# A change to a kernel

A Trainium2 kernel in raw Bass. Each change is traced through the code before it is run; then its result is given, and at the end why.

## The inputs

From the reference program:

~~~python
kernel_name = 'mk_seq_preln_d1_jaxref_r8_5d24b1'
~~~

The reference program's inputs, by name, type and shape:

~~~text
L0_attn_hidden_states: float32 [2, 1024, 128]
L0_attn_queries: float32 [128, 128]
L0_ffn_ln1_w: float32 [128]
L0_ffn_ln2_w: float32 [128]
L0_ffn_wqkv: float32 [192, 128]
L0_ffn_wo: float32 [128, 128]
L0_ffn_gate_w: float32 [8, 128]
L0_ffn_w13: float32 [8, 512, 128]
L0_ffn_w2: float32 [8, 128, 256]
~~~

## The kernel

This version passes the check below. Parts that the changes do not touch are left out, as marked.

~~~python
import concourse.bass as bass
from concourse import mybir
from contextlib import ExitStack
P = 128
B, S, HID = 2, 1024, 128
NH, NKV, HD = 16, 4, 8
REP = NH // NKV
E, FFN = 8, 256
EPS = 1e-5
T = S // P
C2 = 512
NC_ = S // C2
TC = C2 // P
NG = B * NKV
QK0, RQ0, K0, RK0, V0 = 0, 128, 256, 288, 320
WQK = 352
# ... lines 17 to 25 left out
STREAM = [("s", u) for u in S_UNITS]
# ... lines 27 to 84 left out
def build_program(nc, x_in, queries, ln1, ln2, wqk, wo_t, gate_t, w13_t, w2_t,
                  cos_q, sin_q, cos_k, sin_k, out):
    F, FR, BF = mybir.dt.float32, mybir.dt.float32r, mybir.dt.bfloat16
    ALU, ACT, AX = mybir.AluOpType, mybir.ActivationFunctionType, mybir.AxisListType
    ctx = ExitStack()
    with ctx:
        def sb(name, shape, dt=F, scope=ctx):
# ... lines 92 to 99 stand in the diff
        y = sb("y", [P, B * T, HID])
        otok = sb("otok", [P, T, NG, 32])
        w13h, w13l = sb("w13h", [P, E, 2 * FFN], FR), sb("w13l", [P, E, 2 * FFN], FR)
        w2h, w2l = sb("w2h", [P, E, 2, HID], FR), sb("w2l", [P, E, 2, HID], FR)
        qmat = sb("qmat", [P, HID])
        ln1c, ln2c = sb("ln1c", [P, 1]), sb("ln2c", [P, 1])
        wqk_sb = sb("wqk_sb", [P, WQK])
        wo_sb = sb("wo_sb", [P, HID])
        gate_sb = sb("gate_sb", [P, E])
        ident = sb("ident", [P, P])
# ... lines 110 to 119 stand in the diff
        mx2 = sb("mx2", [P, TC, REP])
        neg = sb("neg", [P, NC_, REP, 2, TC])
        m_rows = [sb(f"m_rows{c}", [32, P]) for c in range(NC_)]
        o_sb = [sb(f"o_sb{c}", [P, C2]) for c in range(NC_)]
        o_rec = [sb(f"o_rec{c}", [P, TC, REP]) for c in range(NC_)]
        s_ab = ExitStack()
# ... lines 126 to 147 stand in the diff
        s_c = ExitStack()
        h2h, h2l = sb("h2h", [P, B * S], FR, s_c), sb("h2l", [P, B * S], FR, s_c)
        ot = [sb(f"ot{b}", [P, S], F, s_c) for b in range(B)]
        h2 = sb("h2", [P, B * T, HID], F, s_c)
        h2t = sb("h2t", [P, B * S], F, s_c)
# ... lines 153 to 165 left out
        bank = [ctx.enter_context(nc.psum_tensor(f"bank{i}", [P, C2], F)) for i in range(2)]
        pair = [ctx.enter_context(nc.psum_tensor(f"pair{i}", [P, 2, C2], F)) for i in range(2)]
        obank = [ctx.enter_context(nc.psum_tensor(f"obank{i}", [P, C2], F)) for i in range(2)]
        BK = [bank[0][:, :], bank[1][:, :], pair[0][:, 0, :], pair[0][:, 1, :],
              pair[1][:, 0, :], pair[1][:, 1, :], obank[0][:, :], obank[1][:, :]]
        ld_x = [sem(f"ld_x{b}") for b in range(B)]
        ld_w = sem("ld_w")
        ld_rope = sem("ld_rope")
        ld_moe = sem("ld_moe")
# ... lines 175 to 181 stand in the diff
        a_tr = sem("a_tr")
        a_ht = sem("a_ht")
# ... lines 184 to 196 stand in the diff
        s_ready, s_free = sem("s_ready"), sem("s_free")
        m_neg = sem("m_neg")
        n_hi, n_mx = sem("n_hi"), sem("n_mx")
        n_rc = sem("n_rc")
        ld_m = [[sem(f"ld_m{c}{i}") for i in range(2)] for c in range(NC_)]
# ... lines 202 to 208 left out
        c_var, c_rms = sem("c_var"), sem("c_rms")
# ... lines 210 to 220 left out
        d_o, d_tr = sem("d_o"), sem("d_tr")
        d_acc = sem("d_acc")
        st = sem("st")
# ... lines 224 to 233 stand in the diff
        @block.sync
        def _(sp):
            sp.dma_start(x[:, 0:T, :], x_v[0]).then_inc(ld_x[0], 16)
            for dst, src in ((qmat[:, :], queries), (ln1c[:, :], ln1), (ln2c[:, :], ln2),
                             (wqk_sb[:, :], wqk), (wo_sb[:, :], wo_t), (gate_sb[:, :], gate_t)):
                sp.dma_start(dst, src).then_inc(ld_w, 16)
            sp.dma_start(x[:, T:2 * T, :], x_v[1]).then_inc(ld_x[1], 16)
            for dst, src in ((cq, cos_q), (sq, sin_q), (ck, cos_k), (sk, sin_k)):
                sp.dma_start(dst[:, :], src).then_inc(ld_rope, 16)
# ... lines 243 to 283 stand in the diff
                sp.wait_ge(s_free, idx(n, T0) + 1 if c == 0 else idx(n + 1, T1) + 1)
                for r in range(REP):
                    j = r % 2
                    sp.dma_start(
                        tq_stk[par][r // 2][64 * j + 32:64 * j + 34, C2 * c:C2 * (c + 1)].bitcast(F)
                        .rearrange("p (i n) -> p i n", i=TC),
                        m_rows[c][8 * r:8 * (r + 1), :]).then_inc(ld_m[c][par], 16)
            def period(n, par, s_next=True, t_next=True, m_next=True):
                load_m(n, 1, par)
                if s_next:
                    sp.wait_ge(s_ready, idx(n, NE - 1) + 1)
                    load_s(n + 2, par)
                if t_next:
                    sp.wait_ge(pv_done, NS * n)
# ... lines 298 to 307 stand in the diff
                period(1 + 2 * it, 1)
                period(2 + 2 * it, 0)
            period(5, 1)
            period(6, 0, s_next=False)
            period(7, 1, s_next=False, t_next=False, m_next=False)
            def gate_store(b):
                sp.wait_ge(c_gc, 2 * (b + 1))
                sp.dma_start(g_scr[:, S * b:S * (b + 1)], gate_wt[b][:, :]).then_inc(gw_st, 16)
                sp.wait_ge(gw_st, 16 * (b + 1))
            def chunk(ch, first=False):
                for e in range(E):
                    if not (first and e < 4):
                        sp.wait_ge(d_sw, 2 * E * ch + 2 * (e - 4) + 2)
                    sp.dma_start(wbc[e % 4][:, :], g_scr[e:e + 1, bass.ds(C2 * ch, C2)]
                                 .broadcast_to([P, C2])).then_inc(ld_b[e % 4], 16)
                    if e == 5 and not first:
                        result(ch - 1)
            def result(ch):
                sp.wait_ge(d_acc, ch + 1)
                sp.dma_start(out_v[bass.ds(TC * ch, TC), :, :].rearrange("t p d -> p t d"),
                             x[:, bass.ds(TC * ch, TC), :]).then_inc(st, 16)
            gate_store(0)
            sp.wait_ge(pv_done, NS * NG)
# ... lines 331 to 335 left out
            result(B * NC_ - 1)
            sp.wait_ge(st, 16 * B * NC_)
        @block.gpsimd
        def _(pool):
            pool.memset(ident[:, :], 0.0).then_inc(cst, 1)
# ... lines 341 to 351 stand in the diff
                                   base=0, pattern=[[-1, P]], channel_multiplier=1).then_inc(cst, 1)
            pool.affine_select(out=mask_bf[:, :], in_=mask_bf[:, :], compare_op=ALU.is_ge, fill=MASKED,
# ... lines 354 to 361 stand in the diff
            for i in range(2):
                pool.wait_ge(w_hi, 2 + i)
# ... lines 364 to 376 stand in the diff
                        continue
                    for t in range(2):
                        v = 2 * s + t
# ... lines 380 to 383 left out
                        pool.tensor_tensor(tick[:, 1:2], tick[:, 0:1], tick[:, 0:1], ALU.mult)
                        pool.affine_select(out=blk, in_=blk, compare_op=ALU.is_ge, fill=0.0, base=0,
                                           pattern=[[0, 2], [1, P]], channel_multiplier=-1).then_inc(k_done, 1)
                        if last and v == 2 * C_AT["dve0"][1] + 1:
                            c_root(0)
# ... lines 389 to 395 stand in the diff
            period(NG - 1, last=True)
            def chunk(ch, first=False):
                for m in range(2 * E):
# ... lines 399 to 401 left out
                    pool.tensor_tensor(gl[m % 4][:, :], gg[m % 2][:, :], gh[m % 4][:, :].bitcast(F),
                                       ALU.subtract).then_inc(d_lo, 1)
                    if first and m == C_AT["dve1"][1]:
                        c_root(1)
            chunk(0, first=True)
            with pool.Fori(1, B * NC_) as ch:
# ... lines 408 to 457 stand in the diff
                    act.wait_ge(s_ready, idx(n, O0) + 1 if c == 0 else idx(n + 1, O1) + 1)
                act.copy(o_sb[c][:, :], o_acc[:, :]).then_inc(o_cp, 1)
            def c_ot(b, X):
                for c in range(NC_):
                    act.wait_ge(c_tr, 4 * b + c + 1)
                    act.copy(ot[b][:, C2 * c:C2 * (c + 1)], X[c]).then_inc(c_cp, 1)
            def c_h2t(b, X):
                for c in range(NC_):
                    cs = slice(S * b + C2 * c, S * b + C2 * (c + 1))
                    act.wait_ge(c_tr, 4 * b + 2 + c + 1)
                    act.activation(h2t[:, cs], X[c], ACT.Copy, scale=ln2c[:, 0:1]).then_inc(c_cp, 1)
                    act.activation(h2h[:, cs], X[c], ACT.Copy, scale=ln2c[:, 0:1]).then_inc(c_hi, 1)
# ... lines 470 to 491 left out
            def finish():
                act.copy(out_t[:, :], obank[0][:, :]).then_inc(d_o, 1)
            def hi_part(ch, m, first):
# ... lines 495 to 497 left out
                act.copy(gh[m % 4][:, :], gg[m % 2][:, :]).then_inc(d_hi, 1)
# ... lines 499 to 515 left out
            act.wait_ge(d_dn, 2 * E * B * NC_)
            finish()
        @block.vector
        def _(dve):
            steps = [0]
            def link(ins):
                steps[0] += 1
                ins.then_inc(vq, 1)
                dve.wait_ge(vq, steps[0])
            def variance(b):
                for i in range(T * b, T * (b + 1)):
                    last = dve.bn_stats(stats[:, i, :], x[:, i, :])
                link(last)
# ... lines 529 to 599 stand in the diff
                dve.wait_ge(n_hi, 2 * n + c + 1)
                dve.scalar_tensor_tensor(neg[:, c, :, 1, :].bitcast(FR), src, -1.0, neg[:, c, :, 0, :],
                                         ALU.mult, ALU.subtract).then_inc(m_neg, 1)
            def element(n, half, par, e, no, bk):
                kind, u = STREAM[e]
                dve.wait_ge(s_ready, no + 1)
                src = S_BANKS[bk]
                if kind == "s":
                    i, k0, nb, heads = u
                    w = nb * P
                    dst = mx[:, i // TC, i % TC, heads[0]:heads[-1] + 1] if k0 == 0 \
                        else mx2[:, i - TC, heads[0]:heads[-1] + 1]
                    dve.reduce_max(dst, src[:, 0:w * len(heads)].rearrange("p (h k) -> p h k", h=len(heads)),
                                   AX.X).then_inc(s_free, 1)
# ... lines 614 to 627 left out
            def rows(n, half, par, c, src):
                if not (isinstance(n, int) and n == 0):
                    dve.wait_ge(ld_m[c][1 - par], 64 * (half + par))
                dve.tensor_copy(m_rows[c][:, :], src[0:32, 0:P]).then_inc(s_free, 1)
            def o_norm(n, c, bk):
                src = bk.rearrange("p (i h d) -> p i h d", i=TC, h=REP)
                dve.reciprocal(o_rec[c][:, :, :], src[:, :, :, HD]).then_inc(n_rc, 1)
                dve.wait_ge(n_rc, 2 * n + c + 1)
                dst = otok[:, TC * c:TC * (c + 1), bass.ds(n, 1), :].rearrange("p i g (h d) -> p (i g) h d", h=REP)
                dve.tensor_tensor(dst, src[:, :, :, 0:HD],
                                  o_rec[c][:, :, :].unsqueeze(3).broadcast_to([P, TC, REP, HD]),
                                  ALU.mult).then_inc(s_free, 1)
# ... lines 640 to 650 left out
            def c_stats(b, X):
# ... lines 652 to 659 left out
                dve.scalar_tensor_tensor(r, mv2[:, :, 1], EPS, r, ALU.add, ALU.add).then_inc(c_var, 1)
# ... lines 661 to 671 left out
            def c_shift(b, X):
                dve.wait_ge(c_lg, b + 1)
                src = X[0][:, 0:T * E].rearrange("p (t e) -> p t e", t=T)
# ... lines 675 to 677 left out
            def c_top2(b, X):
# ... lines 679 to 690 left out
                dve.tensor_tensor(gate_w[:, bt[b], :], ex[:, :, :],
                                  r8[:, 1, :].unsqueeze(2).broadcast_to([P, T, E]), ALU.mult).then_inc(c_w, 1)
            def c_gate_rows(b, X):
                for c in range(NC_):
                    dve.wait_ge(c_gt, 2 * b + c + 1)
                    dve.tensor_copy(gate_wt[b][:, C2 * c:C2 * (c + 1)], X[c][0:E, :]).then_inc(c_gc, 1)
# ... lines 697 to 715 left out
            def sum_up(ch):
                dve.wait_ge(d_tr, ch + 1)
                xs = x[:, bass.ds(TC * ch, TC), :].rearrange("p t d -> p (t d)")
                dve.tensor_tensor(xs, xs, obank[1][:, :], ALU.add).then_inc(d_acc, 1)
            def chunk(ch, first=False):
                for m in range(2 * E):
# ... lines 722 to 725 left out
                    dve.tensor_tensor(sw[m % 2][:, :], silu[m % 2][:, :], wbc[e % 4][:, :],
                                      ALU.mult).then_inc(d_sw, 1)
# ... lines 728 to 731 left out
                    dve.tensor_tensor(gg[m % 2][:, :], sw[m % 2][:, :], pair[m % 2][:, 0, :],
                                      ALU.mult).then_inc(d_g, 1)
# ... lines 734 to 737 left out
                    if first:
                        for i, f in enumerate(C_STEPS):
# ... lines 740 to 742 left out
            with dve.Fori(1, B * NC_) as ch:
                chunk(ch)
# ... lines 745 to 804 stand in the diff
                if isinstance(n, int) and n >= NG:
                    pe.wait_ge(s_free, no)
                elif not (isinstance(no, int) and no < NSB):
                    pe.wait_ge(s_free, no - NSB + 1)
                if kind == "s":
# ... lines 810 to 816 stand in the diff
                    last = pe.matmul(o, sq_stk[par][:, P * i:P * (i + 1)],
                                     sk_stk[par][:, heads[0]:heads[0] + nh, P * k0:P * k0 + w],
                                     start=True, stop=not diag)
                    if diag:
                        last = pe.matmul(o[:, :, w - P:w], ident_bf[:, :],
                                         mask_bf[:, :].unsqueeze(1).broadcast_to([P, nh, P]),
                                         start=False, stop=True)
                    last.then_inc(s_ready, 1)
                elif kind == "t":
                    g, c = (n, 0) if e == T0 else (n - 1, 1)
                    pe.wait_ge(m_neg, 2 * g + c + 1)
                    pe.transpose(bk[0:32, 0:P], neg[:, c, :, :, :].rearrange("p h s i -> p (h s i)"),
                                 ident[:, :]).then_inc(s_ready, 1)
# ... lines 830 to 847 left out
            def c_attn(b, X):
                pe.wait_ge(s_free, TAIL if b == 0 else len(_ORDER))
                if b == 1:
                    pe.wait_ge(e_done, NU * NG)
                for c in range(NC_):
                    for i in range(TC):
                        src = otok[:, TC * c + i, NKV * b:NKV * (b + 1), :].rearrange("p g d -> p (g d)")
# ... lines 855 to 886 left out
            def period(n, half, par, first=False, last=False):
                for item in ITEMS:
                    kind, s = item[0], item[1]
# ... lines 890 to 892 left out
                    elif kind == "st":
# ... lines 894 to 896 left out
                        if s == 0 and t == 0:
                            pe.wait_ge(ld_t[par], 16 * 7 * (half + 1))
                        if j == 0 and t == 0:
                            pe.wait_ge(ld_m[c][par], 64 * (half + 1))
# ... lines 901 to 912 left out
                    elif kind == "pv":
                        if s >= LAG:
                            if s - LAG == 0 and not first:
                                pe.wait_ge(o_cp, 2 * n)
                            if s - LAG == TC:
                                pe.wait_ge(o_cp, 2 * n + 1)
                            times_v(n, par, s - LAG)
                        elif not first:
                            times_v(n - 1, 1 - par, NS - LAG + s)
# ... lines 922 to 928 stand in the diff
                period(2 + 2 * it, it + 1, 0)
            period(NG - 1, 3, 1, last=True)
            for s in range(NS - LAG, NS):
                times_v(NG - 1, 1, s)
            pe.wait_ge(w_lo, 3)
            pe.wait_ge(c_lo, 1)
            pe.wait_ge(o_cp, 2 * NG)
# ... lines 936 to 950 left out
            def chunk(ch, first=False):
                for m in range(2 * E):
                    for which, bk, free, ready in ((0, bank[m % 2][:, :], d_s, d_a),
# ... lines 954 to 960 left out
                        last.then_inc(ready, 1)
# ... lines 962 to 985 left out
def _rope_tables():
# ... lines 987 to 990 left out
    cos, sin = np.cos(ang).astype(np.float32), np.sin(ang).astype(np.float32)
    sin = sin * np.where(np.arange(HD) < HD // 2, -1.0, 1.0).astype(np.float32)[:, None]
    scale = np.float32(HD ** -0.5)
    cq, sq = np.tile(cos * scale, (NH, 1)), np.tile(sin * scale, (NH, 1))
# ... lines 995 to 998 left out
def kernel(**inputs):
# ... lines 1000 to 1003 left out
    turned = (np.arange(HD) + HD // 2) % HD
# ... lines 1005 to 1024 left out
    args = [nc.dram_tensor(k, v.shape, mybir.dt.from_np(v.dtype), kind="ExternalInput").ap()
            for k, v in arrays.items()]
    args.append(nc.dram_tensor("result", (B, S, HID), mybir.dt.float32, kind="ExternalOutput").ap())
# ... lines 1028 to 1030 left out
~~~

## The check

Each version is built for the chip and then run in the instruction-level simulator with its race detector on. The run must end, and the outputs must be finite and agree with the reference within bounds. A version can fail by a data race, a semaphore race, a deadlock, NaN or inf, wrong values, a read of memory that it has not written, or a refusal by the build. The simulator fills memory that was never written with NaN and refuses most reads of bytes that still belong to an earlier tile. The race detector takes semaphore waits and drains, with what follows from them, as order. Queue order serves between TensorE's matmuls and transposes, except in the row-tile case below; on another engine it does not order a compute instruction's write after an earlier compute instruction's read, whatever the distance. It also counts as data races, when nothing orders them, two engines on one PSUM bank and 32-partition quadrant, reads included; two matmuls from different row tiles of one tiling mode into one bank and quadrant; and two Pool instructions in which different Q7 cores both read or both write the same 16 partitions, the cores being counted from each operand's start partition. A wait on an engine's compute instruction covers its earlier compute instructions. Most reads of SBUF or PSUM bytes last written under another tensor's name are refused, padding included.

## Change 1, to the kernel above

~~~diff
--- before.py
+++ after.py
@@ -92,8 +92,8 @@
             return scope.enter_context(nc.sbuf_tensor(name, shape, dt))
         def sem(name):
             return ctx.enter_context(nc.semaphore(name))
-        q_scr = nc.dram_tensor("q_scr", [NG, P, S], F, kind="Internal").ap()
-        k_scr = nc.dram_tensor("k_scr", [NG, 32, S], F, kind="Internal").ap()
+        q_scr = nc.dram_tensor("q_scr", [4, NG * REP * HD, S], F, kind="Internal").ap()
+        k_scr = nc.dram_tensor("k_scr", [4, NG * HD, S], F, kind="Internal").ap()
         g_scr = nc.dram_tensor("g_scr", [E, B * S], F, kind="Internal").ap()
         v_scr = nc.dram_tensor("v_scr", [NG, P, T * 32], F, kind="Internal").ap()
         x = sb("x", [P, B * T, HID])
@@ -110,10 +110,11 @@
         ident_bf, mask_bf = sb("ident_bf", [P, P], BF), sb("mask_bf", [P, P], BF)
         tick = sb("tick", [P, 2])
         tri = sb("tri", [P, E, E])
-        eps_c, m_half = sb("eps_c", [P, 1]), sb("m_half", [P, T])
+        m_half = sb("m_half", [P, 2, T])
         stats = sb("stats", [P, B * T, 6])
         mv = sb("mv", [P, B * T, 2])
-        var_t, rstd = sb("var_t", [P, B * T]), sb("rstd", [P, B * T])
+        var_t = sb("var_t", [P, B, 2, T])
+        rstd = sb("rstd", [P, B, 2, T])
         rms = sb("rms", [P, B * T])
         gate_w = sb("gate_w", [P, B * T, E])
         mx = sb("mx", [P, NC_, TC, REP])
@@ -126,22 +127,31 @@
         w13r, w2r = sb("w13r", [P, E, 2 * FFN], F, s_ab), sb("w2r", [P, E, 2, HID], F, s_ab)
         sk_stk = [sb(f"sk_stk{i}", [P, REP, S], FR, s_ab) for i in range(2)]
         s_a = ExitStack()
-        h_a = [sb(f"h_a{b}", [P, T, HID], F, s_a) for b in range(B)]
-        ht_a = [sb(f"ht_a{b}", [P, S], F, s_a) for b in range(B)]
-        g_sb = [sb(f"g_sb{b}", [P, HID], F, s_a) for b in range(B)]
-        m_sb = [sb(f"m_sb{b}", [P, HID], F, s_a) for b in range(B)]
-        cq, sq = sb("cq", [P, S], F, s_a), sb("sq", [P, S], F, s_a)
-        ck, sk = sb("ck", [64, C2], F, s_a), sb("sk", [64, C2], F, s_a)
-        t_cos, t_sin = sb("t_cos", [P, C2], F, s_a), sb("t_sin", [P, C2], F, s_a)
-        q_hi, q_lo = sb("q_hi", [P, S], FR, s_a), sb("q_lo", [P, S], FR, s_a)
-        k_hi, k_lo = sb("k_hi", [64, C2], FR, s_a), sb("k_lo", [64, C2], FR, s_a)
-        vaug = sb("vaug", [P, NKV, T, 32], F, s_a)
+        h_a, ht_a, g_sb, m_sb, q_hi, q_lo, k_hi, k_lo, vaug = [], [], [], [], [], [], [], [], []
+        for b in range(B):
+            h_a.append(sb(f"h_a{b}", [P, T, HID], F, s_a))
+            ht_a.append(sb(f"ht_a{b}", [P, S], F, s_a))
+            g_sb.append(sb(f"g_sb{b}", [P, HID], F, s_a))
+            m_sb.append(sb(f"m_sb{b}", [P, HID], F, s_a))
+            q_hi.append(sb(f"q_hi{b}", [P, S], FR, s_a))
+            q_lo.append(sb(f"q_lo{b}", [P, S], FR, s_a))
+            k_hi.append(sb(f"k_hi{b}", [64, C2], FR, s_a))
+            k_lo.append(sb(f"k_lo{b}", [64, C2], FR, s_a))
+            if b == 0:
+                cq, sq = sb("cq", [P, S], F, s_a), sb("sq", [P, S], F, s_a)
+                ck, sk = sb("ck", [64, C2], F, s_a), sb("sk", [64, C2], F, s_a)
+                t_cos = [sb(f"t_cos{i}", [P, C2], F, s_a) for i in range(2)]
+                t_sin = sb("t_sin", [P, C2], F, s_a)
+                vaug.append(sb("vaug0", [P, NKV, T, 32], F, s_a))
+        vaug.append(sb("vaug1", [P, NKV, T, 32], F, s_a))
         s_a.close()
         s_b = ExitStack()
         sq_stk = [sb(f"sq_stk{i}", [P, S], FR, s_b) for i in range(2)]
-        tq_stk = [[sb(f"tq_stk{i}{t}", [P, S], FR, s_b) for t in range(2)] for i in range(2)]
-        tk_stk = [sb(f"tk_stk{i}", [P, S], FR, s_b) for i in range(2)]
-        v_stk = [sb(f"v_stk{i}", [P, T, 32], F, s_b) for i in range(2)]
+        tq_stk, tk_stk, v_stk = [], [], []
+        for i in range(2):
+            tq_stk.append([sb(f"tq_stk{i}{t}", [P, S], FR, s_b) for t in range(2)])
+            tk_stk.append(sb(f"tk_stk{i}", [P, S], FR, s_b))
+            v_stk.append(sb(f"v_stk{i}", [P, T, 32], F, s_b))
         pt = sb("pt", [P, NPB, 2, C2], F, s_b)
         s_b.close()
         s_ab.close()
@@ -175,7 +185,6 @@
         cst = sem("cst")
         zeroed = sem("zeroed")
         vq = sem("vq")
-        aq = sem("aq")
         a_var = sem("a_var")
         a_std = sem("a_std")
         a_h = sem("a_h")
@@ -184,13 +193,13 @@
         a_g, a_gs = sem("a_g"), sem("a_gs")
         a_m, a_ms = sem("a_m"), sem("a_ms")
         a_att, a_x1 = sem("a_att"), sem("a_x1")
-        a_qk = sem("a_qk")
-        a_rope = sem("a_rope")
+        a_qk = [sem(f"a_qk{b}") for b in range(B)]
         a_v, a_vs = sem("a_v"), sem("a_vs")
+        a_mul = sem("a_mul")
         a_sum = sem("a_sum")
         a_hi = sem("a_hi")
         a_lo = sem("a_lo")
-        scr = sem("scr")
+        scr = [sem(f"scr{b}") for b in range(B)]
         w_hi, w_lo = sem("w_hi"), sem("w_lo")
         ld_s = [sem(f"ld_s{i}") for i in range(2)]
         ld_t = [sem(f"ld_t{i}") for i in range(2)]
@@ -224,10 +233,10 @@
         block = ctx.enter_context(nc.Block())
         out_v = out.rearrange("b (t p) d -> (b t) p d", p=P)
         x_v = x_in.rearrange("b (t p) d -> b p t d", p=P)
+        SCR_DONE = 16 * (2 * NC_ + 2 * NC_ + 1)
         S_BANKS = [BK[0], BK[1], BK[7]]
         o_acc = obank[0]
-        def tr_bank(b, k, c):
-            return BK[4 * b + (1 if k < 4 else 2) + c]
+        XA = [(BK[0], BK[1], BK[6], BK[7]), (BK[2], BK[3], BK[4], BK[5])]
         BANKS_C = [(BK[0], BK[1]), (BK[3], BK[5])]
         C_AT = {"act": (3, 11, 15, 4, 9, 12), "dve0": (2, 3, 4, 6, 7, 8, 10), "dve1": (5, 6, 7, 10, 11, 12, 15),
                 "pe0": (1, 2, 5, 6, 9), "pe1": (3, 5, 9, 10, 14)}
@@ -243,41 +252,44 @@
             sp.dma_start(w13r[:, :, :], w13_t.rearrange("e h f -> h e f")).then_inc(ld_moe, 16)
             sp.dma_start(w2r[:, :, :, :],
                          w2_t.rearrange("e (t p) h -> p e t h", p=P)).then_inc(ld_moe, 16)
-            for b in range(B):
+            def write_scratch(b):
                 sp.wait_ge(a_hi, 3 * b + 1)
                 sp.wait_ge(a_lo, 3 * b + 1)
-                for part, slots in ((k_hi, (0, 2)), (k_lo, (1, 3))):
-                    for s in slots:
-                        for c in range(NC_):
-                            sp.dma_start(
-                                k_scr[NKV * b:NKV * (b + 1), HD * s:HD * (s + 1), C2 * c:C2 * (c + 1)],
-                                part[32 * c:32 * (c + 1), :].bitcast(F)).then_inc(scr, 16)
+                rows_ = NKV * HD
+                kv = k_scr.rearrange("(s r) m n -> m s r n", r=2)[rows_ * b:rows_ * (b + 1)]
+                for r, part in enumerate((k_hi[b], k_lo[b])):
+                    for c in range(NC_):
+                        sp.dma_start(kv[:, :, r, C2 * c:C2 * (c + 1)],
+                                     part[32 * c:32 * (c + 1), :].bitcast(F).unsqueeze(1)
+                                     .broadcast_to([32, 2, C2])).then_inc(scr[b], 16)
+                qv = q_scr.rearrange("(s r) m n -> m s r n", r=2)[P * b:P * (b + 1)]
                 for c in range(NC_):
                     sp.wait_ge(a_hi, 3 * b + 2 + c)
                     sp.wait_ge(a_lo, 3 * b + 2 + c)
-                    qv = q_scr[NKV * b:NKV * (b + 1)].rearrange("g (h s d) n -> (g h) s d n", h=REP, s=4)
-                    for part, slots in ((q_hi, (0, 1)), (q_lo, (2, 3))):
-                        for s in slots:
-                            sp.dma_start(qv[:, s, :, C2 * c:C2 * (c + 1)],
-                                         part[:, C2 * c:C2 * (c + 1)].bitcast(F)).then_inc(scr, 16)
+                    for s, part in enumerate((q_hi[b], q_lo[b])):
+                        sp.dma_start(qv[:, s, :, C2 * c:C2 * (c + 1)],
+                                     part[:, C2 * c:C2 * (c + 1)].bitcast(F).unsqueeze(1)
+                                     .broadcast_to([P, 2, C2])).then_inc(scr[b], 16)
                 sp.wait_ge(a_vs, b + 1)
                 sp.dma_start(v_scr[NKV * b:NKV * (b + 1)].rearrange("g p n -> p g n"),
-                             vaug[:, :, :, :].rearrange("p g t n -> p g (t n)")).then_inc(scr, 16)
-                sp.wait_ge(scr, 16 * 17 * (b + 1))
+                             vaug[b][:, :, :, :].rearrange("p g t n -> p g (t n)")).then_inc(scr[b], 16)
+            def q_rows(n, r):
+                return q_scr[:, bass.ds(REP * HD * n + HD * r, HD), :]
+            def k_rows(n):
+                return k_scr[:, bass.ds(HD * n, HD), :]
             def load_s(n, par):
-                sp.dma_start(sq_stk[par][:, :].bitcast(F), q_scr[bass.ds(n, 1), :, :]).then_inc(ld_s[par], 16)
                 for r in range(REP):
-                    sp.dma_start(sk_stk[par][32 * r:32 * (r + 1), r, :].bitcast(F),
-                                 k_scr[bass.ds(n, 1), :, :]).then_inc(ld_s[par], 16)
+                    sp.dma_start(sq_stk[par][32 * r:32 * (r + 1), :].bitcast(F), q_rows(n, r)).then_inc(ld_s[par], 16)
+                    sp.dma_start(sk_stk[par][32 * r:32 * (r + 1), r, :].bitcast(F), k_rows(n)).then_inc(ld_s[par], 16)
             def load_t(n, par):
                 for t in range(2):
                     for j in range(2):
                         r = 2 * t + j
                         sp.dma_start(tq_stk[par][t][64 * j:64 * j + 32, :].bitcast(F),
-                                     q_scr[bass.ds(n, 1), 32 * r:32 * (r + 1), :]).then_inc(ld_t[par], 16)
+                                     q_rows(n, r)).then_inc(ld_t[par], 16)
                 for j in range(2):
                     sp.dma_start(tk_stk[par][64 * j:64 * j + 32, :].bitcast(F),
-                                 k_scr[bass.ds(n, 1), :, :]).then_inc(ld_t[par], 16)
+                                 k_rows(n)).then_inc(ld_t[par], 16)
                 sp.dma_start(v_stk[par][:, :, :].rearrange("p t n -> p (t n)"),
                              v_scr[bass.ds(n, 1), :, :]).then_inc(ld_t[par], 16)
             def load_m(n, c, par):
@@ -298,10 +310,15 @@
                     load_t(n + 1, 1 - par)
                 if m_next:
                     load_m(n + 1, 0, 1 - par)
+            write_scratch(0)
             sp.wait_ge(zeroed, 2)
-            for par in range(2):
-                load_s(par, par)
-                load_t(par, par)
+            sp.wait_ge(scr[0], SCR_DONE)
+            load_s(0, 0)
+            load_t(0, 0)
+            load_s(1, 1)
+            write_scratch(1)
+            sp.wait_ge(scr[1], SCR_DONE)
+            load_t(1, 1)
             load_m(0, 0, 0)
             period(0, 0, t_next=False)
             with sp.Fori(0, 2) as it:
@@ -341,11 +358,8 @@
             pool.memset(ident_bf[:, :], 0.0).then_inc(cst, 1)
             pool.memset(mask_bf[:, :], 0.0).then_inc(cst, 1)
             pool.memset(tri[:, :, :], 1.0).then_inc(cst, 1)
-            pool.memset(eps_c[:, :], EPS).then_inc(cst, 1)
             pool.memset(tick[:, :], 0.0).then_inc(cst, 1)
-            pool.memset(m_half[:, :], -0.5)
-            for i in range(2):
-                pool.memset(sk_stk[i][:, :, :].bitcast(F), 0.0).then_inc(zeroed, 1)
+            pool.memset(m_half[:, :, :], -0.5).then_inc(cst, 1)
             pool.wait_ge(cst, 6)
             for m in (ident, ident_bf):
                 pool.affine_select(out=m[:, :], in_=m[:, :], compare_op=ALU.not_equal, fill=1.0,
@@ -354,8 +368,28 @@
                                base=0, pattern=[[-1, P]], channel_multiplier=1).then_inc(cst, 1)
             pool.affine_select(out=tri[:, :, :], in_=tri[:, :, :], compare_op=ALU.is_gt, fill=0.0,
                                base=0, pattern=[[1, E], [-1, E]], channel_multiplier=0).then_inc(cst, 1)
-            pool.memset(vaug[:, :, :, HD:HD + 1], 1.0).then_inc(cst, 1)
-            pool.memset(vaug[:, :, :, HD + 1:32], 0.0).then_inc(cst, 1)
+            for b in range(B):
+                pool.memset(vaug[b][:, :, :, HD:HD + 1], 1.0).then_inc(cst, 1)
+                pool.memset(vaug[b][:, :, :, HD + 1:32], 0.0).then_inc(cst, 1)
+            def power(b, n):
+                pool.wait_ge(a_var, n)
+                pool.tensor_tensor(rstd[:, b, :, :], var_t[:, b, :, :], m_half[:, :, :],
+                                   ALU.pow).then_inc(a_std, 1)
+            def zero(i):
+                pool.memset(sk_stk[i][:, :, :].bitcast(F), 0.0).then_inc(zeroed, 1)
+            power(0, 1)
+            power(1, 2)
+            zero(0)
+            power(0, 3)
+            power(1, 4)
+            zero(1)
+            pool.wait_ge(zeroed, 2)
+            for i in range(2):
+                pool.wait_ge(scr[i], SCR_DONE)
+                for j in range(2):
+                    pool.wait_ge(cst, 14 + 2 * i + j)
+                    pool.memset(tk_stk[i][64 * j + 32:64 * j + 34, :].bitcast(F), 1.0).then_inc(cst, 1)
+            pool.wait_ge(cst, 18)
             pool.wait_ge(w_hi, 1)
             pool.tensor_tensor(w2l[:, :, :, :], w2r[:, :, :, :], w2h[:, :, :, :].bitcast(F),
                                ALU.subtract).then_inc(w_lo, 1)
@@ -364,13 +398,6 @@
                 e0, e1 = i * E // 2, (i + 1) * E // 2
                 pool.tensor_tensor(w13l[:, e0:e1, :], w13r[:, e0:e1, :],
                                    w13h[:, e0:e1, :].bitcast(F), ALU.subtract).then_inc(w_lo, 1)
-            pool.wait_ge(scr, 16 * 17 * B)
-            pool.wait_ge(w_lo, 3)
-            for i in range(2):
-                for j in range(2):
-                    pool.wait_ge(cst, 12 + 2 * i + j)
-                    pool.memset(tk_stk[i][64 * j + 32:64 * j + 34, :].bitcast(F), 1.0).then_inc(cst, 1)
-            pool.wait_ge(cst, 16)
             def period(n, last=False):
                 for s, (c, j) in enumerate(SLOTS):
                     if not DIAG[s]:
@@ -389,7 +416,7 @@
             def c_root(b):
                 pool.wait_ge(c_var, b + 1)
                 r = rms[:, T * b:T * (b + 1)]
-                pool.tensor_tensor(r, r, m_half[:, :], ALU.pow).then_inc(c_rms, 1)
+                pool.tensor_tensor(r, r, m_half[:, 0, :], ALU.pow).then_inc(c_rms, 1)
             period(0)
             with pool.Fori(1, NG - 1) as n:
                 period(n)
@@ -408,50 +435,42 @@
                 chunk(ch)
         @block.scalar
         def _(act):
-            act.wait_ge(cst, 12)
-            def root(b, n):
-                act.wait_ge(a_var, n)
-                act.activation(var_t[:, T * b:T * (b + 1)], var_t[:, T * b:T * (b + 1)], ACT.Sqrt,
-                               bias=eps_c[:, 0:1]).then_inc(a_std, 1)
-            def copy_t(b, dst, k, scale=None):
-                for c in range(NC_):
-                    act.wait_ge(a_tr, k + c + 1)
-                    src = tr_bank(b, k, c)
+            def copy_t(b, n, banks, scale=None):
+                for c in range(NC_):
+                    act.wait_ge(a_tr, 2 * n + c + 1)
+                    dst = ht_a[b][:, C2 * c:C2 * (c + 1)]
                     if scale is None:
-                        act.copy(dst[:, C2 * c:C2 * (c + 1)], src).then_inc(a_ht, 1)
+                        act.copy(dst, banks[c]).then_inc(a_ht, 1)
                     else:
-                        act.activation(dst[:, C2 * c:C2 * (c + 1)], src, ACT.Copy,
-                                       scale=scale).then_inc(a_ht, 1)
-            root(0, 1)
-            root(1, 2)
-            copy_t(0, ht_a[0], 0)
-            copy_t(1, ht_a[1], 2)
-            root(0, 3)
-            root(0, 4)
-            root(1, 5)
-            root(1, 6)
+                        act.activation(dst, banks[c], ACT.Copy, scale=scale).then_inc(a_ht, 1)
+            for b in range(B):
+                X = XA[b]
+                act.wait_ge(a_g, b + 1)
+                act.copy(g_sb[b][:, :], X[0][:, 0:HID]).then_inc(a_gs, 1)
+                copy_t(b, b, X[1:3])
+                act.wait_ge(a_m, b + 1)
+                act.copy(m_sb[b][:, :], X[3][:, 0:HID]).then_inc(a_ms, 1)
+            for b in range(B):
+                copy_t(b, B + b, XA[b][2:4], ln1c[:, 0:1])
+            for b in range(B):
+                act.wait_ge(a_sum, 3 * b + 1)
+                act.copy(k_hi[b][:, :], t_cos[(3 * b) % 2][0:64, :]).then_inc(a_hi, 1)
+                act.wait_ge(a_sum, 3 * b + 2)
+                act.copy(q_hi[b][:, 0:C2], t_cos[(3 * b + 1) % 2][:, :]).then_inc(a_hi, 1)
+                act.wait_ge(a_v, b + 1)
+                act.wait_ge(cst, 14)
+                act.copy(vaug[b][:, :, :, 0:HD].rearrange("p g t d -> p t g d"),
+                         XA[b][2][:, 0:T * NKV * HD].rearrange("p (t g d) -> p t g d", t=T, g=NKV)
+                         ).then_inc(a_vs, 1)
+                act.wait_ge(a_sum, 3 * b + 3)
+                act.copy(q_hi[b][:, C2:S], t_cos[(3 * b + 2) % 2][:, :]).then_inc(a_hi, 1)
             act.wait_ge(ld_moe, 32)
             act.copy(w2h[:, :, :, :], w2r[:, :, :, :]).then_inc(w_hi, 1)
             for i in range(2):
                 e0, e1 = i * E // 2, (i + 1) * E // 2
                 act.copy(w13h[:, e0:e1, :], w13r[:, e0:e1, :]).then_inc(w_hi, 1)
-            act.wait_ge(ld_w, 16 * 6)
-            copy_t(0, ht_a[0], 4, ln1c[:, 0:1])
-            copy_t(1, ht_a[1], 6, ln1c[:, 0:1])
-            for b in range(B):
-                if b:
-                    act.wait_ge(scr, 16 * 17)
-                act.wait_ge(a_sum, 3 * b + 1)
-                act.copy(k_hi[:, :], t_cos[0:64, :]).then_inc(a_hi, 1)
-                act.wait_ge(a_sum, 3 * b + 2)
-                act.copy(q_hi[:, 0:C2], t_cos[:, :]).then_inc(a_hi, 1)
-                act.wait_ge(a_v, b + 1)
-                act.copy(vaug[:, :, :, 0:HD].rearrange("p g t d -> p t g d"),
-                         BK[4 * b + 2][:, 0:T * NKV * HD].rearrange("p (t g d) -> p t g d", t=T, g=NKV)
-                         ).then_inc(a_vs, 1)
-                act.wait_ge(a_sum, 3 * b + 3)
-                act.copy(q_hi[:, C2:S], t_cos[:, :]).then_inc(a_hi, 1)
-            act.wait_ge(scr, 16 * 17 * B)
+            act.wait_ge(scr[0], SCR_DONE)
+            act.wait_ge(scr[1], SCR_DONE)
             def o_copy(n, c):
                 act.wait_ge(pv_done, NS * n + (TC if c == 0 else NS))
                 if not (isinstance(n, int) and n == 0):
@@ -529,71 +548,67 @@
                 for i in range(T * b, T * (b + 1)):
                     last = dve.bn_aggr(mv[:, i, :], stats[:, i, :])
                 link(last)
-            def inverse_root(b, n):
-                dve.wait_ge(a_std, n)
-                link(dve.reciprocal(rstd[:, T * b:T * (b + 1)], var_t[:, T * b:T * (b + 1)]))
+                dve.tensor_scalar(var_t[:, b, 0, :], mv[:, bt[b], 1], EPS, None, ALU.add)
+                dve.tensor_scalar(var_t[:, b, 1, :], mv[:, bt[b], 1], 1.0 + EPS, EPS * EPS,
+                                  ALU.mult, ALU.add).then_inc(a_var, 1)
+            def normalise(b, dst, which, ready=None):
+                for i in range(T):
+                    k = T * b + i
+                    last = dve.tensor_scalar(dst(i), x[:, k, :], mv[:, k, 0:1],
+                                             rstd[:, b, which, i:i + 1], ALU.subtract, ALU.mult)
+                    if ready is not None and i % TC == TC - 1:
+                        last.then_inc(ready, 1)
             bt = [slice(T * b, T * (b + 1)) for b in range(B)]
             for b in range(B):
                 dve.wait_ge(ld_x[b], 16)
                 variance(b)
-                dve.tensor_copy(var_t[:, bt[b]], mv[:, bt[b], 1]).then_inc(a_var, 1)
-            for b in range(B):
-                inverse_root(b, b + 1)
-                for i in range(T):
-                    k = T * b + i
-                    last = dve.tensor_scalar(h_a[b][:, i, :], x[:, k, :], mv[:, k, 0:1], rstd[:, k:k + 1],
-                                             ALU.subtract, ALU.mult)
-                last.then_inc(a_h, 1)
-            for b in range(B):
-                dve.wait_ge(a_g, b + 1)
-                dve.tensor_copy(g_sb[b][:, :], BK[4 * b][:, 0:HID]).then_inc(a_gs, 1)
-            for b in range(B):
-                dve.wait_ge(a_m, b + 1)
-                dve.tensor_copy(m_sb[b][:, :], BK[4 * b + 3][:, 0:HID]).then_inc(a_ms, 1)
+                dve.wait_ge(a_std, b + 1)
+                normalise(b, lambda i: h_a[b][:, i, :], 0, a_h)
             for b in range(B):
                 for c in range(NC_):
                     dve.wait_ge(a_att, 2 * b + c + 1)
                     xs = x[:, T * b + TC * c:T * b + TC * (c + 1), :].rearrange("p t d -> p (t d)")
-                    last = dve.tensor_tensor(xs, xs, BK[4 * b + c], ALU.add)
+                    last = dve.tensor_tensor(xs, xs, XA[b][c], ALU.add)
                     last.then_inc(a_x1, 1)
                 dve.wait_ge(a_x1, 2 * (b + 1))
                 variance(b)
-                dve.tensor_copy(var_t[:, bt[b]], mv[:, bt[b], 1]).then_inc(a_var, 1)
-                inverse_root(b, 3 + 2 * b)
-                link(dve.tensor_tensor(rms[:, bt[b]], rstd[:, bt[b]], rstd[:, bt[b]], ALU.mult))
-                dve.tensor_tensor(var_t[:, bt[b]], rms[:, bt[b]], mv[:, bt[b], 1], ALU.mult).then_inc(a_var, 1)
-                for i in range(T):
-                    k = T * b + i
-                    last = dve.tensor_scalar(y[:, k, :], x[:, k, :], mv[:, k, 0:1], rstd[:, k:k + 1],
-                                             ALU.subtract, ALU.mult)
-                link(last)
-                dve.wait_ge(a_std, 4 + 2 * b)
-                link(dve.reciprocal(rms[:, bt[b]], var_t[:, bt[b]]))
-                dve.wait_ge(a_ms, b + 1)
-                for i in range(T):
-                    k = T * b + i
-                    last = dve.tensor_scalar(h_a[b][:, i, :], y[:, k, :], rms[:, k:k + 1], None, ALU.mult)
-                last.then_inc(a_h, 1)
+                dve.wait_ge(a_std, B + b + 1)
+                normalise(b, lambda i: h_a[b][:, i, :], 1, a_h)
+            normalise(0, lambda i: y[:, i, :], 0)
             dve.wait_ge(ld_rope, 64)
-            def rotate(n, rows, direct, turned, cos, sin, hi, lo, b):
-                dve.wait_ge(a_qk, n + 1)
+            def lo_part(n):
+                b, i = n // 3, n % 3
+                t = t_cos[n % 2]
+                dve.wait_ge(a_hi, n + 1)
+                if i == 0:
+                    dve.tensor_tensor(k_lo[b][:, :], t[0:64, :], k_hi[b][:, :].bitcast(F),
+                                      ALU.subtract).then_inc(a_lo, 1)
+                else:
+                    cs = slice(C2 * (i - 1), C2 * i)
+                    dve.tensor_tensor(q_lo[b][:, cs], t[:, :], q_hi[b][:, cs].bitcast(F),
+                                      ALU.subtract).then_inc(a_lo, 1)
+            for n in range(3 * B):
+                b, i = n // 3, n % 3
+                X = XA[b]
+                if i == 0:
+                    rows_, direct, turned, cos, sin = 64, X[2][0:64, :], X[3][0:64, :], ck[:, :], sk[:, :]
+                else:
+                    cs = slice(C2 * (i - 1), C2 * i)
+                    rows_, direct, turned, cos, sin = P, X[0], X[1], cq[:, cs], sq[:, cs]
+                tc_, ts_ = t_cos[n % 2][0:rows_, :], t_sin[0:rows_, :]
+                if n >= 2:
+                    dve.wait_ge(a_lo, n - 1)
+                dve.wait_ge(a_qk[b], i + 1)
+                dve.tensor_tensor(tc_, direct, cos, ALU.mult)
                 if n:
-                    dve.wait_ge(a_hi, n)
-                last = dve.tensor_tensor(t_cos[0:rows, :], direct, cos, ALU.mult)
-                link(dve.tensor_tensor(t_sin[0:rows, :], turned, sin, ALU.mult))
-                last = dve.tensor_tensor(t_cos[0:rows, :], t_cos[0:rows, :], t_sin[0:rows, :], ALU.add)
-                last.then_inc(a_sum, 1)
-                dve.wait_ge(a_hi, n + 1)
-                dve.tensor_tensor(lo, t_cos[0:rows, :], hi.bitcast(F), ALU.subtract).then_inc(a_lo, 1)
-                dve.wait_ge(a_lo, n + 1)
-            for b in range(B):
-                X = BK[4 * b:4 * b + 4]
-                rotate(3 * b, 64, X[2][0:64, :], X[3][0:64, :], ck[:, :], sk[:, :],
-                       k_hi[:, :], k_lo[:, :], b)
-                for c in range(NC_):
-                    cs = slice(C2 * c, C2 * (c + 1))
-                    rotate(3 * b + 1 + c, P, X[0], X[1], cq[:, cs], sq[:, cs], q_hi[:, cs], q_lo[:, cs], b)
-            dve.wait_ge(scr, 16 * 17 * B)
+                    dve.wait_ge(a_sum, n)
+                dve.tensor_tensor(ts_, turned, sin, ALU.mult).then_inc(a_mul, 1)
+                if n:
+                    lo_part(n - 1)
+                dve.wait_ge(a_mul, n + 1)
+                dve.tensor_tensor(tc_, tc_, ts_, ALU.add).then_inc(a_sum, 1)
+            lo_part(3 * B - 1)
+            normalise(1, lambda i: y[:, T + i, :], 0)
             def negate(n, c):
                 src = mx[:, c, :, :].rearrange("p i h -> p h i")
                 dve.tensor_scalar(neg[:, c, :, 0, :].bitcast(FR), src, -1.0, None, ALU.mult).then_inc(n_hi, 1)
@@ -745,60 +760,69 @@
             sum_up(B * NC_ - 1)
         @block.tensor
         def _(pe):
-            pe.wait_ge(cst, 12)
-            def transposes(b, k):
-                for c in range(NC_):
+            pe.wait_ge(cst, 14)
+            def transposes(b, n, banks):
+                for c in range(NC_):
+                    pe.wait_ge(a_h, 2 * n + c + 1)
                     for i in range(TC):
-                        last = pe.transpose(tr_bank(b, k, c)[:, P * i:P * (i + 1)],
-                                            h_a[b][:, TC * c + i, :], ident[:, :])
+                        last = pe.transpose(banks[c][:, P * i:P * (i + 1)], h_a[b][:, TC * c + i, :],
+                                            ident[:, :])
                     last.then_inc(a_tr, 1)
             for b in range(B):
-                pe.wait_ge(a_h, b + 1)
+                X = XA[b]
                 for i in range(T):
-                    last = pe.matmul(BK[4 * b][:, 0:HID], h_a[b][:, i, :], h_a[b][:, i, :],
+                    if i % TC == 0:
+                        pe.wait_ge(a_h, 2 * b + i // TC + 1)
+                    last = pe.matmul(X[0][:, 0:HID], h_a[b][:, i, :], h_a[b][:, i, :],
                                      start=i == 0, stop=i == T - 1)
                 last.then_inc(a_g, 1)
-                transposes(b, 2 * b)
-            pe.wait_ge(ld_w, 16 * 6)
-            for b in range(B):
+                transposes(b, b, X[1:3])
+                if b == 0:
+                    pe.wait_ge(ld_w, 16 * 6)
                 pe.wait_ge(a_gs, b + 1)
-                pe.matmul(BK[4 * b + 3][:, 0:HID], qmat[:, :], g_sb[b][:, :], start=True,
+                pe.matmul(X[3][:, 0:HID], qmat[:, :], g_sb[b][:, :], start=True,
                           stop=True).then_inc(a_m, 1)
-            for b in range(B):
                 pe.wait_ge(a_ms, b + 1)
-                pe.wait_ge(a_ht, 2 * (b + 1))
-                for c in range(NC_):
+                for c in range(NC_):
+                    pe.wait_ge(a_ht, 2 * b + c + 1)
                     for i in range(TC):
                         t = TC * c + i
-                        last = pe.matmul(BK[4 * b + c][:, P * i:P * (i + 1)], ht_a[b][:, P * t:P * (t + 1)],
+                        last = pe.matmul(X[c][:, P * i:P * (i + 1)], ht_a[b][:, P * t:P * (t + 1)],
                                          m_sb[b][:, :], start=True, stop=True)
                     last.then_inc(a_att, 1)
-            for b in range(B):
-                pe.wait_ge(a_h, B + b + 1)
-                transposes(b, 2 * B + 2 * b)
-            for b in range(B):
-                X = BK[4 * b:4 * b + 4]
+            def project_k(b):
+                X = XA[b]
                 pe.wait_ge(a_ht, 2 * B + 2 * (b + 1))
                 for bk, w0 in ((X[2], K0), (X[3], RK0)):
                     for c in range(NC_):
                         last = pe.matmul(bk[32 * c:32 * (c + 1), :], wqk_sb[:, w0:w0 + 32],
                                          ht_a[b][:, C2 * c:C2 * (c + 1)], start=True, stop=True)
-                last.then_inc(a_qk, 1)
-                for c in range(NC_):
-                    if c:
-                        pe.wait_ge(a_sum, 3 * b + 2)
-                    for bk, w0 in ((X[0], QK0), (X[1], RQ0)):
-                        last = pe.matmul(bk, wqk_sb[:, w0:w0 + P], ht_a[b][:, C2 * c:C2 * (c + 1)],
-                                         start=True, stop=True)
-                    last.then_inc(a_qk, 1)
-                    if c == 0:
-                        pe.wait_ge(a_sum, 3 * b + 1)
-                        for i in range(T):
-                            last = pe.matmul(X[2][:, 32 * i:32 * (i + 1)], ht_a[b][:, P * i:P * (i + 1)],
-                                             wqk_sb[:, V0:V0 + 32], start=True, stop=True)
-                        last.then_inc(a_v, 1)
-            pe.wait_ge(a_lo, 3 * B)
-            pe.wait_ge(a_vs, B)
+                last.then_inc(a_qk[b], 1)
+            def project_q(b, c):
+                if c:
+                    pe.wait_ge(a_sum, 3 * b + 2)
+                for bk, w0 in ((XA[b][0], QK0), (XA[b][1], RQ0)):
+                    last = pe.matmul(bk, wqk_sb[:, w0:w0 + P], ht_a[b][:, C2 * c:C2 * (c + 1)],
+                                     start=True, stop=True)
+                last.then_inc(a_qk[b], 1)
+            def project_v(b):
+                pe.wait_ge(a_sum, 3 * b + 1)
+                for i in range(T):
+                    last = pe.matmul(XA[b][2][:, 32 * i:32 * (i + 1)], ht_a[b][:, P * i:P * (i + 1)],
+                                     wqk_sb[:, V0:V0 + 32], start=True, stop=True)
+                last.then_inc(a_v, 1)
+            transposes(0, B, XA[0][2:4])
+            project_k(0)
+            project_q(0, 0)
+            transposes(1, B + 1, XA[1][2:4])
+            project_v(0)
+            project_q(0, 1)
+            project_k(1)
+            project_q(1, 0)
+            project_v(1)
+            project_q(1, 1)
+            pe.wait_ge(a_lo, 3)
+            pe.wait_ge(a_vs, 1)
             def element(n, half, par, e, no, bk):
                 kind, u = STREAM[e]
                 bk = S_BANKS[bk]
@@ -810,7 +834,7 @@
                     i, k0, nb, heads = u
                     w = nb * P
                     if UNIT_OF[e] == 0:
-                        pe.wait_ge(ld_s[par], 16 * 5 * (half + 1))
+                        pe.wait_ge(ld_s[par], 16 * 8 * (half + 1))
                     diag = k0 + nb - 1 == i
                     nh = len(heads)
                     o = bk[:, 0:w * nh].rearrange("p (h k) -> p h k", h=nh)
@@ -922,7 +946,9 @@
             for e in range(NE):
                 if issued(0, e):
                     element(0, 0, 0, e, idx(0, e), bank_no(0, e))
-            pe.wait_ge(cst, 16)
+            pe.wait_ge(cst, 18)
+            pe.wait_ge(a_lo, 3 * B)
+            pe.wait_ge(a_vs, B)
             period(0, 0, 0, first=True)
             with pe.Fori(0, 3) as it:
                 period(1 + 2 * it, it, 1)
~~~

### Trace

1. Hunks in order.
 - Scratch: `q_scr` becomes [4,256,S] and `k_scr` [4,64,S].
 - Constants: `eps_c` goes; `m_half`, `var_t` and `rstd` gain a two-way axis.
 - SBUF: phase-A buffers are kept per batch, `t_cos` has two copies, and `s_b` is reordered.
 - Semaphores: `aq` and `a_rope` go, `a_qk` and `scr` become per batch, `a_mul` is new.
 - PSUM: `XA` replaces `tr_bank`.
 - SP: scratch writes use broadcast sources; loads read [4,8,S] blocks; batch 1 is written after three loads.
 - Pool: `power` computes roots, `cst` is renumbered, and the `tk_stk` ones follow `scr[i]`.
 - ACT, DVE and PE: statistics, norms, rope and projections are reordered; `ld_s` counts 8 DMAs; the PE waits move.

2. `cst`. Six memsets (ident, ident_bf, mask_bf, tri, tick, m_half) give 6, and the wait is 6. Four selects give 10 and four vaug memsets 14. Four `tk_stk` memsets wait for 14, 15, 16, 17 and give 18. PE waits for 14 then 18, ACT for 14. The counts agree.

3. Does the larger phase A fit? Persistent bytes per partition: x, y, otok 24576; w13h/l 32768; w2h/l 16384; qmat, wqk, wo, ident 2944; the two bf16 masks 512; o_sb 4096; m_rows 1024; and stats 384, gate_w 512, tri, neg 256 each, mv, var_t, rstd, mx 128 each, o_rec 128, m_half, rms, mx2 64 each, plus ln, gate, tick 128 at 32-byte padding. That is 84672. w13r, w2r and sk_stk add 57344.
 Phase A: each batch has 4096·4 + 512·2 + 2048·2 = 21504, twice 43008; cq and sq 8192; ck and sk 4096; t_cos and t_sin 6144; vaug 8192; total 69632. The sum is 211648. The Trainium skill gives about 208 KiB usable, so about 1,200 bytes remain. `s_b` without `pt` is 34816; NPB is not printed, but that region's size is unchanged.

4. Overlay. Batch 0's buffers occupy 0..21504 of the phase region. sq_stk0, sq_stk1, tq0x, tk0 and v0 end exactly at 21504. So within the phase region `load_s(0,0)`, `load_t(0,0)` and `load_s(1,1)` touch only batch 0's bytes. Are their readers finished? `scr[0]` at 144 needs a_hi 3, a_lo 3 and a_vs 1. a_sum 3 follows a_qk[0] 3, the last PE read of ht_a0, which stands behind `project_v(0)`. h_a0, g_sb0 and m_sb0 were read earlier on PE.
 The i=1 stacks cover cq, sq, ck, sk and 1024 bytes of t_cos0 (21504..34816). `load_t(1,1)` waits for scr[1], hence a_lo 6 and the final rope reads. `pt` starts at 34816; ACT waits for both scr counts first. All are ordered.

5. SCR_DONE: k has 2 parts × 2 columns = 4, q has 4, v has 1; 9·16 = 144, as written.
 Layout: `(s r)` makes slot 2s+r. k fixes r and broadcasts over s: hi in 0,2 and lo in 1,3. q fixes s: hi in 0,1 and lo in 2,3. Both match the removed slot tuples. Row for n, head r is 32n+8r, with batch 1 from 128; k uses 8n, batch 1 from 32. [4,8,S] read in order gives the 32 rows slot·8+d. Could unequal DMA shapes be refused? `load_m` already sends 8 rows to a [2,4,128] view, so splitting partitions this way builds and runs. `ld_s` gets 4+4 DMAs; 16·8 agrees.

6. Statistics. `variance` ends in `a_var`, giving 1,2,3,4; Pool's `power` takes those in order, and DVE waits for a_std 1,2,3,4. The second weight is 1/sqrt(var(1+EPS)+EPS²), the product of two normalisations: (var+EPS)(var/(var+EPS)+EPS). The old sequence computed that product in two stages.
 Does the second pass overwrite mv or stats still being read? `dve.wait_ge(a_x1, 2 * (b + 1))` waits on DVE's own later add, covering earlier reads. Pool rewrites rstd only after a_var 3, behind DVE's first normalise. Batch 1 follows the same lines at 4. m_half is covered by cst 6. Pool pow is legal by the existing `c_root`.

7. a_h: two per normalise, so 1,2 / 3,4 / 5,6 / 7,8; PE waits 2n+c+1 for n=0..3. a_tr and a_ht run likewise to 8, with `project_k` at 6 and 8. The second write of h_a0 follows a_att 2, after PE's reads. ACT's second write of ht_a0 follows a_tr 5, after PE's attention reads. ACT lost its ld_w wait while reading ln1c: PE passes ld_w 96 before a_tr 5, so the chain closes it.

8. PSUM for batch 0, banks 0,1,6,7. Gram in 0, transposes in 1 and 6, m in 7; attention writes 0 after a_gs and 1 after a_ht 2. New transposes use 6,7 after a_ht 2 and a_ms. k uses 6,7 after a_ht 6; q uses 0,1 after a_h 6, behind DVE's adds; v uses 6 after a_sum 1; second q after a_sum 2. Batch 1 on 2,3,4,5 has the same chain with a_h 8, a_sum 4 and 5. Early score elements use 0,1,7 after a_lo 3 and a_vs 1, so every batch-0 reader is done. Pair banks 2–5 are entered after a_lo 6 and a_vs 2.

9. Rope. n=0: multiply, multiply, a_mul 1, a_sum 1. n=1 writes the other t_cos; t_sin waits for a_sum 1; lo_part(0) waits for a_hi 1. n=2 reuses t_cos0 after a_lo 1, whose instruction itself waited for ACT's a_hi 1. n=3 waits for a_qk[1] 1 and then lo_part(2) for a_hi 3. n=5 waits for a_lo 4; the tail gives a_lo 6. ACT reads t_cos[(3b+i)%2], the same index. Each add waits for a_mul n+1, which covers both products.

10. Can it hang? ACT's copy of batch 1 transposes precedes k_hi, but needs only a_h 8, finished before DVE's rope, and PE reaches it after project_q(0,0) without needing a_sum. project_v(0) then needs a_sum 1, which DVE gives unaided. SP's scratch 1 needs ACT, DVE, Pool as far as `zeroed` 2, and PE's projections, all issued before PE's score loop. Pool waits for scr[1] before the period, while PE waits for cst 18; scr[1] needs neither Pool's period nor PE's. `zeroed` needs only a_var. No cycle appears.

11. Pool cores: `tk_stk` memsets start at partitions 32 and 96, so core 0 writes where another core wrote earlier. `zeroed` 2 is waited for, each memset waits for the previous count, and cst 18 closes the last one. The ones rows lie over dead q_lo0, k_hi0, k_lo0 or ck/sk bytes by the scr waits.

12. Weighing. The riskiest access is `load_s(1,1)` into sq_stk1, over ht_a0, while batch 1 still runs; `sp.wait_ge(scr[0], SCR_DONE)` closes it through a_hi, a_lo and a_vs. The SBUF margin of about 1,200 bytes is the next concern and closes by the sum. No fault was found, so a pass is expected.

Verdict before the run: it passes the check (chance of passing: 85 in 100).

### Result

The version passed the check.

## Why change 1 passed

A near version failed with a data race:

~~~text
RaceCondition: Single-core race (core 0)
WRITE(t_cos1) without proper synchronization with prior op READ(t_cos1) which is DVE instruction #126, but this WRITE is only synchronized with DVE instructions through #125.
Prior Instruction I-1767 : DVE TensorTensor wait:S[a_hi]>=2 out=[dt.float32r@q_lo0_set:[[1024, 128], [1, 512]]] in=[dt.float32@t_cos1_set:[[512, 128], [1, 512]], dt.float32@q_hi0_set:[[1024, 128], [1, 512]]] op=AluOpType.subtract  update:S[a_lo]++1
Current Instruction I-1771 : DVE TensorTensor wait:S[a_qk1]>=1 out=[dt.float32@t_cos1_set:[[512, 64], [1, 512]]] in=[dt.float32@pair1_set:[[1024, 64], [1, 512]], dt.float32@ck_set:[[512, 64], [1, 512]]] op=AluOpType.mult 
~~~

From that version to this one:

~~~diff
--- before.py
+++ after.py
@@ -384,4 +384,5 @@
             power(1, 4)
             zero(1)
+            pool.wait_ge(zeroed, 2)
             for i in range(2):
                 pool.wait_ge(scr[i], SCR_DONE)
@@ -389,4 +390,5 @@
                     pool.wait_ge(cst, 14 + 2 * i + j)
                     pool.memset(tk_stk[i][64 * j + 32:64 * j + 34, :].bitcast(F), 1.0).then_inc(cst, 1)
+            pool.wait_ge(cst, 18)
             pool.wait_ge(w_hi, 1)
             pool.tensor_tensor(w2l[:, :, :, :], w2r[:, :, :, :], w2h[:, :, :, :].bitcast(F),
@@ -595,4 +597,6 @@
                     rows_, direct, turned, cos, sin = P, X[0], X[1], cq[:, cs], sq[:, cs]
                 tc_, ts_ = t_cos[n % 2][0:rows_, :], t_sin[0:rows_, :]
+                if n >= 2:
+                    dve.wait_ge(a_lo, n - 1)
                 dve.wait_ge(a_qk[b], i + 1)
                 dve.tensor_tensor(tc_, direct, cos, ALU.mult)
~~~

The likeliest place to break was DVE's reuse of the two `t_cos` buffers. Product n overwrites `t_cos[n % 2]`, which `lo_part(n - 2)` read one trip earlier. `dve.wait_ge(a_lo, n - 1)` holds the write until that read has finished.

The near version lacks that wait, and also two Pool waits, on `zeroed` and `cst`, which its message does not concern. The message names the pair at n=3: the READ is `lo_part(1)` (I-1767, `a_hi>=2`, output `q_lo0`), and the WRITE is the `ck` product into `t_cos1` (I-1771, `a_qk1>=1`). No other wait covers it: the `a_mul` 3 wait precedes n=3 but stands for an instruction before `lo_part(1)`, and `project_k(1)` sits behind only `a_sum` 2, which also precedes it. With the wait, n=3 needs `a_lo` 2, which `lo_part(1)` raises.

By the same trace of waits, n=4 is equally open without the line (not run). Trips 2 and 5 are covered anyway, since `project_q(b, 1)` waits for `a_sum` 2 or 5.

The kernel before the change had one `t_cos` and ended each `rotate` with `dve.wait_ge(a_lo, n + 1)`. The deciding rule is the check's: queue order outside TensorE does not order a compute instruction's write after an earlier compute instruction's read.

The trace in hindsight. Step 9 decided it: "n=2 reuses t_cos0 after a_lo 1" and "n=5 waits for a_lo 4" are right. It passes over the `a_lo` waits of n=3 and n=4, the two trips where nothing else orders the write, and step 12 ranks `load_s(1,1)` as riskiest instead.

Step 3's total recounts to 211648, leaving about 1,200 bytes, but that phase A is the largest region rests on left-out tensor lines and the unprinted NPB. Step 5's acceptance of the partition-splitting DMAs was argued by analogy with `load_m`. The build settles both; the run shows the values for the simulator, not for the chip.

To carry over. When a VectorE temporary becomes double-buffered and its last read moves a trip later, check on every trip which wait covers that read before the overwrite; a wait through another engine may cover some trips and miss others.
